# A change to a kernel

A Trainium2 kernel in Tile for eight cores. Each change is traced through the code before it is run; then its result is given, and at the end why.

## The inputs

From the reference program:

~~~python
kernel_name = 'mk_xattn_ffn_d1_seqx_r4_265d83'
~~~

The reference program's inputs, by name, type and shape, before any split over the cores:

~~~text
x: bfloat16 [16, 128, 256]
ctx_1024: bfloat16 [16, 128, 256]
L0_xattn_igate_kernel: bfloat16 [768, 8]
L0_xattn_igate_bias: bfloat16 [8]
L0_xattn_fgate_kernel: bfloat16 [768, 8]
L0_xattn_fgate_bias: bfloat16 [8]
L0_ffn_switch_w: bfloat16 [256, 8]
L0_ffn_switch_b: bfloat16 [8]
L0_ffn_w1: bfloat16 [8, 256, 1024]
L0_ffn_b1: bfloat16 [8, 1024]
L0_ffn_w2: bfloat16 [8, 1024, 256]
L0_ffn_b2: bfloat16 [8, 256]
~~~

## The kernel

This version passes the check below.

~~~python
import math
from concourse import mybir
from concourse.libnrt import CoreAddress, get_dma_mask_from_physical, logical_to_physical_core_id
A = mybir.AluOpType
AF = mybir.ActivationFunctionType
AX = mybir.AxisListType
F32 = mybir.dt.float32
BF = mybir.dt.bfloat16
U32 = mybir.dt.uint32
I16 = mybir.dt.int16
I32 = mybir.dt.int32
EN = mybir.EngineType
NEG = -1.0e30
def input_shard_spec():
    m = ("core_a", "core_b", "hbm")
    return {"x": (m, None, None), "ctx_1024": (m, None, None)}
def kernel(tc, ins, outs):
    nc = tc.nc
    with (
        tc.sbuf_pool(name="const", bufs=1) as cp,
        tc.sbuf_pool(name="work", bufs=2) as wp,
        tc.psum_pool(name="psT", bufs=2) as ppT,
        tc.psum_pool(name="psL", bufs=4) as ppL,
        tc.psum_pool(name="psQ", bufs=2) as ppQ,
        tc.manual_schedule(engines={EN.PE, EN.Activation, EN.DVE, EN.Pool, EN.SP}),
    ):
        body(tc, nc, ins, outs[0], cp, wp, {"T": ppT, "L": ppL, "Q": ppQ})
def body(tc, nc, ins, out, cp, wp, pools):
    V, S_, G_, P_ = nc.vector, nc.scalar, nc.gpsimd, nc.tensor
    cnt = [0]
    def sb(shape, dt, name):
        return cp.tile(shape, dt, name=name)
    def wk(shape, dt, name, b):
        return wp.tile(shape, dt, name=f"{name}{b}", tag=name)
    def ps(shape, dt, tag):
        cnt[0] += 1
        return pools[tag].tile(shape, dt, tag=tag, name=f"ps{cnt[0]}")
    S_.preload_act_table_set("natural_log_exp_and_others")
    xt = sb([128, 2, 256], BF, "xt")
    ct = sb([128, 2, 256], BF, "ct")
    wg = sb([128, 2, 6, 32], BF, "wg")
    gbr = sb([2, 2, 32], BF, "gbr")
    swb = sb([128, 2, 8], BF, "swb")
    sbb = sb([1, 8], BF, "sbb")
    b1r = sb([64, 128], BF, "b1r")
    b2t = sb([128, 256], BF, "b2t")
    w1t = sb([128, 8, 2, 1024], BF, "w1t")
    w2t = sb([128, 8, 8, 256], BF, "w2t")
    def load(o, i):
        nc.sync.dma_start(out=o, in_=i)
    def load_w1(e):
        load(w1t[:, e], ins["L0_ffn_w1"][e].rearrange("(k p) f -> p k f", p=128))
    def load_w2(e, f0=0, f1=8):
        load(w2t[:, e, f0:f1], ins["L0_ffn_w2"][e].rearrange("(k p) d -> p k d", p=128)[:, f0:f1])
    ones = sb([128, 128], BF, "ones")
    zb = sb([128, 256], BF, "zb")
    onesf = sb([128, 128], F32, "onesf")
    kz = sb([128, 4, 2, 2, 128], BF, "kz")
    vext = sb([128, 2, 8, 41], BF, "vext")
    every = sb([128, 2, 8, 256], BF, "every")
    V.memset(ones[:], 1.0)
    V.memset(zb[:], 0.0)
    NM = sb([128, 128], BF, "NM")
    V.memset(NM[64:128, :], 0.0)
    V.memset(wg[:], 0.0)
    V.memset(gbr[:], 0.0)
    V.memset(onesf[:], 1.0)
    V.memset(vext[:, :, :, 32:33], 1.0)
    V.memset(kz[:].bitcast(U32), 0)
    V.memset(b2t[:], 0.0)
    load(xt[:], ins["x"].rearrange("b p d -> p b d"))
    load(ct[:], ins["ctx_1024"].rearrange("b p d -> p b d"))
    load(wg[:, 0, :, 0:8], ins["L0_xattn_igate_kernel"].rearrange("(k p) h -> p k h", p=128))
    load(wg[:, 1, :, 0:8], ins["L0_xattn_fgate_kernel"].rearrange("(k p) h -> p k h", p=128))
    load_w1(0)
    for g, nm in enumerate(("L0_xattn_igate_bias", "L0_xattn_fgate_bias")):
        load(gbr[g : g + 1, :, 0:8], ins[nm].rearrange("(o h) -> o h", o=1).unsqueeze(1).to_broadcast([1, 2, 8]))
    load(swb[:], ins["L0_ffn_switch_w"].rearrange("(k p) e -> p k e", p=128))
    load_w2(0)
    load(sbb[:], ins["L0_ffn_switch_b"].rearrange("(o e) -> o e", o=1))
    load_w1(1)
    load(b1r[:], ins["L0_ffn_b1"].rearrange("e (k f) -> (e k) f", f=128))
    load(b2t[0:8, :], ins["L0_ffn_b2"][:, :])
    load_w2(1)
    for e in range(2, 6):
        load_w1(e)
        load_w2(e)
    load_w1(6)
    load_w1(7)
    load_w2(6)
    for f in (0, 2, 4, 6):
        load_w2(7, f, f + 2)
    ident = sb([128, 128], BF, "ident")
    G_.affine_select(out=ident[:], in_=ones[:], pattern=[[-1, 128]], compare_op=A.is_equal, fill=0.0, base=0, channel_multiplier=1)
    maskneg = sb([128, 128], BF, "maskneg")
    G_.affine_select(out=maskneg[:], in_=zb[:, 0:128], pattern=[[1, 128]], compare_op=A.is_ge, fill=NEG, base=0, channel_multiplier=-1)
    gsel = sb([2, 2, 128], BF, "gsel")
    G_.affine_select(out=gsel[:], in_=ones[0:2, :].unsqueeze(1).to_broadcast([2, 2, 128]), pattern=[[-1, 2], [0, 128]], compare_op=A.is_equal, fill=0.0, base=0, channel_multiplier=1)
    hmask = sb([128, 4], BF, "hmask")
    G_.affine_select(out=hmask[:], in_=ones[:, 0:4], pattern=[[-32, 4]], compare_op=A.is_ge, fill=0.0, base=0, channel_multiplier=1)
    G_.affine_select(out=hmask[:], in_=hmask[:], pattern=[[32, 4]], compare_op=A.is_ge, fill=0.0, base=31, channel_multiplier=-1)
    ident_f = sb([128, 128], F32, "ident_f")
    G_.affine_select(out=ident_f[:], in_=onesf[:], pattern=[[-1, 128]], compare_op=A.is_equal, fill=0.0, base=0, channel_multiplier=1)
    tri = sb([128, 128], BF, "tri")
    G_.affine_select(out=tri[:], in_=ones[:], pattern=[[1, 128]], compare_op=A.is_ge, fill=0.0, base=0, channel_multiplier=-1)
    esel = sb([128, 4, 128], BF, "esel")
    G_.affine_select(out=esel[:].rearrange("p q (j s) -> p q j s", j=2), in_=ones[:, 0:1].unsqueeze(2).unsqueeze(3).to_broadcast([128, 4, 2, 64]), pattern=[[-2, 4], [-1, 2], [0, 64]], compare_op=A.is_equal, fill=0.0, base=0, channel_multiplier=1)
    b2s = sb([128, 4, 256], BF, "b2s")
    iota = sb([128, 512], I16, "iota")
    iota8 = sb([128, 8], F32, "iota8")
    sel2 = sb([128, 64], BF, "sel2")
    xn = sb([128, 2, 256], BF, "xn")
    st = sb([128, 2, 6], F32, "st")
    mv = sb([128, 2, 2], F32, "mv")
    rs1 = sb([128, 2], F32, "rs1")
    xT = sb([128, 2, 2, 128], BF, "xT")
    kT = sb([128, 2, 2, 128], BF, "kT")
    qT = sb([128, 2, 2, 128], BF, "qT")
    px = ps([128, 2, 2, 128], F32, "T")
    pk = ps([128, 2, 2, 128], BF, "T")
    gp = ps([64, 2, 128], F32, "L")
    pl = [ps([128, 4, 128], F32, "L") for _ in range(3)]
    mneg4 = maskneg[:].unsqueeze(1).to_broadcast([128, 4, 128])
    def warm(n, t):
        for _ in range(n):
            P_.matmul(t, lhsT=zb[:, 0:128], rhs=zb[:], start=True, stop=True)
    def prefill(i):
        P_.matmul(pl[i][:], lhsT=ident[:], rhs=mneg4, start=True, stop=False)
    warm(8, pl[0][:, 0:2, :])
    for b in range(2):
        for k in range(2):
            P_.matmul(px[:, b, k, :], lhsT=xt[:, b, k * 128 : (k + 1) * 128], rhs=ident[:], start=True, stop=True)
    for b in range(2):
        for k in range(2):
            P_.transpose(pk[:, b, k, :], ct[:, b, k * 128 : (k + 1) * 128], ident[:])
    warm(2, pl[0][:, 0:2, :])
    P_.matmul(gp[:], lhsT=zb[0:1, 0:64], rhs=zb[0:1, :], start=True, stop=False)
    for b in range(2):
        V.bn_stats(st[:, b, :], xt[:, b, :])
    for b in range(2):
        V.bn_aggr(mv[:, b, :], st[:, b, :])
    S_.activation(rs1[:], mv[:, :, 1], AF.Ln, bias=1e-5)
    S_.activation(rs1[:], rs1[:], AF.Exp, scale=-0.5)
    S_.copy(xT[:], px[:])
    V.tensor_copy(kT[:], pk[:])
    for b in range(2):
        V.tensor_scalar(out=xn[:, b, :], in0=xt[:, b, :], scalar1=mv[:, b, 0:1], scalar2=rs1[:, b : b + 1], op0=A.subtract, op1=A.mult)
    V.tensor_copy(kz[96:128, 3], kT[96:128])
    G_.tensor_copy(kz[0:32, 0], kT[0:32])
    G_.tensor_copy(kz[32:64, 1], kT[32:64])
    S_.copy(kz[64:96, 2], kT[64:96])
    pq = [ps([128, 2, 128], BF, "T") for _ in range(2)]
    def gate(g, kb, src, last=False):
        for b in range(2):
            P_.matmul(gp[32 * b : 32 * b + 32, g, :], lhsT=wg[:, g, kb, :], rhs=src[:, b, kb % 2, :], start=False, stop=last)
    for kb in (2, 4):
        for g in (1, 0):
            gate(g, kb, kT)
    for b in range(2):
        for k in range(2):
            P_.transpose(pq[b][:, k, :], xn[:, b, k * 128 : (k + 1) * 128], ident[:])
    V.tensor_copy(qT[:, 0], pq[0][:])
    S_.copy(qT[:, 1], pq[1][:])
    for kb in (3, 5):
        for g in (1, 0):
            gate(g, kb, kT)
    P_.matmul(gp[:], lhsT=gbr[:].rearrange("p a b -> p (a b)"), rhs=gsel[:].rearrange("p a b -> p (a b)"), start=False, stop=False)
    for g in (1, 0):
        for kb in (0, 1):
            gate(g, kb, qT, last=(g == 0 and kb == 1))
    V.tensor_tensor(sel2[:], ident[:, 0:64], ident[:, 64:128], op=A.add)
    swm = pl[2][:, 3, 0:8]
    for k in range(2):
        P_.matmul(swm, lhsT=ones[:], rhs=swb[:, k, :], start=(k == 0), stop=(k == 1))
    wbc = sb([128, 4, 8], BF, "wbc")
    swc = sb([128, 8], BF, "swc")
    V.scalar_tensor_tensor(out=wbc[:], in0=swm.unsqueeze(1).to_broadcast([128, 4, 8]), scalar=-1.0 / 256.0, in1=hmask[:].unsqueeze(2).to_broadcast([128, 4, 8]), op0=A.mult, op1=A.mult)
    V.tensor_scalar(out=swc[:], in0=swm, scalar1=-1.0 / 256.0, scalar2=None, op0=A.mult)
    az = sb([64, 128], F32, "az")
    mz = sb([64, 128], F32, "mz")
    S_.activation(az[:], gp[:, 1, :], AF.Abs)
    S_.activation(az[:], az[:], AF.Exp, scale=-1.0)
    S_.activation(az[:], az[:], AF.Ln, bias=1.0)
    V.tensor_scalar(out=mz[:], in0=gp[:, 1, :], scalar1=0.0, scalar2=None, op0=A.min)
    wbd = sb([128, 2, 4, 8], BF, "wbd")
    for k in range(2):
        G_.tensor_tensor(wbd[:, k], swb[:, k, :].unsqueeze(1).to_broadcast([128, 4, 8]), hmask[:].unsqueeze(2).to_broadcast([128, 4, 8]), op=A.mult)
    for b in range(2):
        G_.tensor_copy(vext[:, b, :, 0:32], ct[:, b, :].rearrange("p (h d) -> p h d", d=32))
    qks = sb([128, 4, 4, 128], BF, "qks")
    pqk = []
    def qk(b, half):
        t = ps([128, 4, 128], F32, "Q")
        pqk.append(t)
        for h in range(4):
            P_.matmul(t[:, h, :], lhsT=kz[:, h, b, half, :], rhs=qT[:, b, half, :], start=True, stop=True)
    def qkev(i):
        S_.activation(qks[:, i], pqk[i][:], AF.Copy, scale=1.0 / math.sqrt(32.0))
    qk(0, 0)
    qk(0, 1)
    prefill(0)
    prefill(1)
    prefill(2)
    pv = ps([128, 5, 32], F32, "T")
    for b in range(2):
        for k in range(2):
            P_.matmul(pv[:, 2 * b + k, :], lhsT=kT[:, b, k, :], rhs=wbd[:, k].rearrange("p a b -> p (a b)"), start=True, stop=False)
            P_.matmul(pv[:, 2 * b + k, :], lhsT=kT[:, b, k, :], rhs=wbc[:].rearrange("p a b -> p (a b)"), start=False, stop=True)
    pw = pv[:, 4, :].rearrange("p (a e) -> p a e", e=8)
    for b in range(2):
        for k in range(2):
            P_.matmul(pw[:, b, :], lhsT=xT[:, b, k, :], rhs=swb[:, k, :], start=(k == 0), stop=False)
            P_.matmul(pw[:, b, :], lhsT=xT[:, b, k, :], rhs=swc[:], start=False, stop=(k == 1))
    P_.matmul(pw[:, 2, :], lhsT=ones[0:1, :], rhs=sbb[:], start=True, stop=True)
    tp = sb([128, 2, 9, 8], F32, "tp")
    sbr = sb([128, 8], F32, "sbr")
    qkev(0)
    qkev(1)
    qk(1, 0)
    qk(1, 1)
    cs = sb([64, 128], F32, "cs")
    g = sb([64, 128], F32, "g")
    M = sb([64, 128], F32, "M")
    Gt = sb([128, 128], BF, "Gt")
    cm = sb([64, 128], F32, "cm")
    V.tensor_tensor_scan(cs[:], mz[:], az[:], 0.0, op0=A.add, op1=A.subtract)
    V.tensor_tensor(g[:], gp[:, 0, :], cs[:], op=A.subtract)
    S_.copy(Gt[0:64, :], g[:])
    qkev(2)
    qkev(3)
    V.tensor_tensor_scan(M[:], g[:], g[:], -3.0e38, op0=A.max, op1=A.max)
    V.tensor_scalar(out=NM[0:64, :], in0=M[:], scalar1=-1.0, scalar2=None, op0=A.mult)
    V.tensor_tensor(Gt[64:128, :], g[:], Gt[0:64, :], op=A.subtract)
    V.tensor_tensor(cm[:], NM[0:64, :], cs[:], op=A.subtract)
    V.tensor_copy(vext[:, :, :, 33:41], pv[:, 0:4, :].rearrange("p (b k) (h e) -> p b (k h) e", b=2, e=8))
    V.tensor_copy(tp[:, :, 8, :], pw[:, 0:2, :])
    V.tensor_copy(sbr[:], pw[:, 2, :])
    CT = [wk([128, 8, 128], BF, "CT", b) for b in range(2)]
    E = sb([128, 64], F32, "E")
    D = {}
    def logd(b, half):
        t = pl[2 * b + half]
        h0 = 32 * b + 4 * half
        for h in range(4):
            P_.matmul(t[:, h, :], lhsT=ident[:, h0 + h : h0 + h + 1].to_broadcast([128, 128]), rhs=NM[:], start=False, stop=False)
        P_.matmul(t[:], lhsT=Gt[:], rhs=sel2[:, h0 : h0 + 4].unsqueeze(2).to_broadcast([128, 4, 128]), start=False, stop=True)
    def expd(b, half):
        D[b, half] = wk([128, 4, 128], BF, "D", f"{b}{half}")
        S_.activation(D[b, half][:], pl[2 * b + half][:], AF.Exp)
    def cmul(b, half):
        V.tensor_tensor(CT[b][:, 4 * half : 4 * half + 4, :], qks[:, 2 * b + half], D[b, half][:], op=A.mult)
    pn = {}
    def num(b, heads):
        if b not in pn:
            pn[b] = ps([128, 8, 41], F32, "T")
        for h in heads:
            P_.matmul(pn[b][:, h, :], lhsT=CT[b][:, h, :], rhs=vext[:, b, h, :], start=True, stop=True)
    G_.iota(iota[:], pattern=[[1024, 8], [1, 64]], base=1, channel_multiplier=0)
    G_.iota(iota8[:], pattern=[[1, 8]], base=0, channel_multiplier=0, allow_small_or_imprecise_dtypes=True)
    G_.memset(every[:].bitcast(U32), 0)
    x1 = sb([128, 2, 256], BF, "x1")
    xn2 = sb([128, 2, 256], BF, "xn2")
    ab, nmean, nT, sq, ss, n1, vv, hn, mv2, st2, rs2, nb2, tr = ({} for _ in range(13))
    lg, m8, i8, nm, ix, p1, pc = ({} for _ in range(7))
    oh = sb([128, 2, 8], BF, "oh")
    S = sb([128, 2, 512], BF, "S")
    es = sb([128, 2], F32, "es")
    prob = sb([128, 2], F32, "prob")
    phl = sb([128, 2, 2], BF, "phl")
    pslot = sb([128, 4], F32, "pslot")
    def norm_0(b):
        ab[b] = wk([128, 8], F32, "ab", b)
        S_.activation(ab[b][:], pn[b][:, :, 32], AF.Abs)
    def norm_1(b):
        n1[b] = wk([128, 8], F32, "n1", b)
        V.scalar_tensor_tensor(out=n1[b][:], in0=E[:, 32 * b : 32 * b + 8], scalar=1e18, in1=ab[b][:], op0=A.min, op1=A.max)
    def norm_2(b):
        V.scalar_tensor_tensor(out=n1[b][:], in0=n1[b][:], scalar=2e-6, in1=n1[b][:], op0=A.add, op1=A.mult)
    def num_T(b, heads):
        if b not in nT:
            nT[b] = ps([128, 2, 128], F32, "Q")
        for h in heads:
            r = 32 * (h % 4)
            P_.matmul(nT[b][r : r + 32, h // 4, :], lhsT=vext[:, b, h, 0:32], rhs=CT[b][:, h, :], start=True, stop=True)
    def square(b):
        sq[b] = wk([128, 2, 128], BF, "sq", b)
        S_.activation(sq[b][:], nT[b][:], AF.Square)
    def sum_squares(b):
        ss[b] = ps([128, 8], F32, "L")
        for k in range(2):
            P_.matmul(ss[b][:, 4 * k : 4 * k + 4], lhsT=sq[b][:, k, :], rhs=hmask[:], start=True, stop=True)
    def norm_3(b):
        vv[b] = wk([128, 8], F32, "vv", b)
        V.scalar_tensor_tensor(out=vv[b][:], in0=ss[b][:], scalar=1e6 / 32.0, in1=n1[b][:], op0=A.mult, op1=A.add)
    def norm_4(b):
        S_.activation(vv[b][:], vv[b][:], AF.Ln, scale=1e-6, bias=1e-18)
        S_.activation(vv[b][:], vv[b][:], AF.Exp, scale=-0.5)
    def res_a(b):
        hn[b] = wk([128, 8, 32], BF, "hn", b)
        V.tensor_tensor(hn[b][:], pn[b][:, :, 0:32], vv[b][:].unsqueeze(2).to_broadcast([128, 8, 32]), op=A.mult)
    def res_b(b, eng):
        eng.tensor_tensor(x1[:, b, :], hn[b][:].rearrange("p h d -> p (h d)"), xt[:, b, :], op=A.add)
    def stat_1(b):
        st2[b] = wk([128, 6], F32, "st2", b)
        V.bn_stats(st2[b][:], x1[:, b, :])
    def stat_2(b):
        mv2[b] = wk([128, 2], F32, "mv2", b)
        V.bn_aggr(mv2[b][:], st2[b][:])
        rs2[b] = wk([128, 1], F32, "rs2", b)
        S_.activation(rs2[b][:], mv2[b][:, 1:2], AF.Ln, bias=1e-5)
        S_.activation(rs2[b][:], rs2[b][:], AF.Exp, scale=-0.5)
    def stat_a(b):
        sm = wk([128, 2], F32, "sm", b)
        jx = wk([128, 256], BF, "jx", b)
        S_.activation(jx[:], x1[:, b, :], AF.Identity, accum_out=sm[:, 0:1])
        S_.activation(jx[:], x1[:, b, :], AF.Square, accum_out=sm[:, 1:2])
        nmean[b] = wk([128, 2], F32, "nmean", b)
        rs2[b] = wk([128, 1], F32, "rs2", b)
        G_.tensor_scalar(out=nmean[b][:, 0:1], in0=sm[:, 0:1], scalar1=-1.0 / 256.0, scalar2=0.0, op0=A.mult, op1=A.add)
        G_.tensor_scalar(out=nmean[b][:, 1:2], in0=sm[:, 0:1], scalar1=nmean[b][:, 0:1], scalar2=256e-5, op0=A.mult, op1=A.add)
        S_.activation(rs2[b][:], sm[:, 1:2], AF.Ln, bias=nmean[b][:, 1:2])
        S_.activation(rs2[b][:], rs2[b][:], AF.Exp, scale=-0.5, bias=math.log(16.0))
    def rout_1(b):
        V.tensor_tensor(tp[:, b, 0:8, :], pn[b][:, :, 33:41], vv[b][:].unsqueeze(2).to_broadcast([128, 8, 8]), op=A.mult)
    def rout_2(b):
        tr[b] = wk([128, 8], F32, "tr", b)
        V.tensor_reduce(tr[b][:], tp[:, b].rearrange("p h e -> p e h"), axis=AX.X, op=A.add)
    def rout_5(b):
        lg[b] = wk([128, 8], F32, "lg", b)
        V.scalar_tensor_tensor(out=lg[b][:], in0=tr[b][:], scalar=rs2[b][:], in1=sbr[:], op0=A.mult, op1=A.add)
    def rout_6(b):
        m8[b] = wk([128, 8], F32, "m8", b)
        V.max(m8[b][:], lg[b][:])
    def rout_7(b):
        i8[b] = wk([128, 8], U32, "i8", b)
        V.max_index(i8[b][:], m8[b][:], lg[b][:])
    def rout_8(b):
        V.tensor_scalar(out=oh[:, b, :], in0=iota8[:], scalar1=i8[b][:, 0:1], scalar2=None, op0=A.is_equal)
    def pool_a(b):
        nm[b] = wk([128, 1], F32, "nm", b)
        G_.tensor_scalar(out=nm[b][:], in0=m8[b][:, 0:1], scalar1=-1.0, scalar2=0.0, op0=A.mult, op1=A.add)
    def slot_0(b):
        ix[b] = wk([128, 1], F32, "ix", b)
        V.tensor_scalar(out=ix[b][:], in0=i8[b][:, 0:1], scalar1=1024.0, scalar2=None, op0=A.mult)
    def pexp(b):
        ex = wk([128, 8], F32, "ex", b)
        S_.activation(ex[:], lg[b][:], AF.Exp, bias=nm[b][:], accum_out=es[:, b : b + 1])
    def nbias(b):
        nb2[b] = wk([128, 1], F32, "nb2", b)
        if b in nmean:
            G_.tensor_scalar(out=nb2[b][:], in0=nmean[b][:, 0:1], scalar1=rs2[b][:], scalar2=0.0, op0=A.mult, op1=A.add)
        else:
            G_.tensor_scalar(out=nb2[b][:], in0=mv2[b][:, 0:1], scalar1=rs2[b][:], scalar2=-1.0, op0=A.mult, op1=A.mult)
    def xnorm(b):
        S_.activation(xn2[:, b, :], x1[:, b, :], AF.Identity, bias=nb2[b][:], scale=rs2[b][:])
    def rank(b):
        pc[b] = ps([128, 8], F32, "QL"[b])
        for j in range(b):
            P_.matmul(pc[b][:], lhsT=ones[:], rhs=oh[:, j, :], start=(j == 0), stop=False)
        P_.matmul(pc[b][:], lhsT=tri[:], rhs=oh[:, b, :], start=(b == 0), stop=True)
    def slot_1(b):
        p1[b] = wk([128, 1], F32, "p1", b)
        jk = wk([128, 8], F32, "jk", b)
        V.scalar_tensor_tensor(out=jk[:], in0=pc[b][:], scalar=1.0, in1=oh[:, b, :], op0=A.mult, op1=A.mult, accum_out=p1[b][:])
    def slot_2(b, lo, hi):
        V.tensor_scalar(out=S[:, b, lo:hi], in0=iota[:, lo:hi], scalar1=ix[b][:], scalar2=p1[b][:], op0=A.subtract, op1=A.is_equal)
    pl.append(ps([128, 4, 128], F32, "L"))
    prefill(3)
    logd(0, 0)
    expd(0, 0)
    logd(0, 1)
    expd(0, 1)
    cmul(0, 0)
    logd(1, 0)
    expd(1, 0)
    cmul(0, 1)
    logd(1, 1)
    expd(1, 1)
    pe = ps([128, 64], F32, "L")
    P_.transpose(pe[:], cm[:], ident_f[0:64, 0:64])
    S_.activation(E[:], pe[:], AF.Exp)
    lower, upper = range(4), range(4, 8)
    num(0, range(8))
    num_T(0, range(8))
    norm_0(0)
    square(0)
    cmul(1, 0)
    num(1, lower)
    num_T(1, lower)
    cmul(1, 1)
    num_T(1, upper)
    sum_squares(0)
    num(1, upper)
    square(1)
    norm_0(1)
    dm = ps([128, 4, 128], F32, "L")
    pb2 = {}
    def bias2(i):
        pb2[i] = ps([128, 2, 256], F32, "L")
        for q in range(2):
            P_.matmul(pb2[i][:, q, :], lhsT=esel[:, 2 * i + q, :], rhs=b2t[:], start=True, stop=True)
    def bias2_copy(i):
        S_.copy(b2s[:, 2 * i : 2 * i + 2, :], pb2[i][:])
    bias2(0)
    sum_squares(1)
    pb = ps([128, 64], BF, "Q")
    P_.transpose(pb[:], b1r[:], ident[0:64, 0:64])
    b1t = sb([128, 64], F32, "b1t")
    bias2(1)
    warm(13, dm[:, 0:2, :])
    norm_1(0)
    norm_2(0)
    norm_3(0)
    norm_4(0)
    norm_1(1)
    norm_2(1)
    bias2_copy(0)
    norm_3(1)
    norm_4(1)
    S_.copy(b1t[:], pb[:])
    res_a(0)
    rout_1(0)
    res_b(0, V)
    stat_a(0)
    res_a(1)
    rout_1(1)
    res_b(1, V)
    rout_2(0)
    stat_1(1)
    rout_2(1)
    stat_2(1)
    acc = [ps([128, 256], F32, "T") for _ in range(2)]
    for b in range(2):
        P_.matmul(acc[b][:], lhsT=ident[:], rhs=x1[:, b, :], start=True, stop=False)
    warm(6, dm[:, 0:2, :])
    rout_5(0)
    nbias(0)
    xnorm(0)
    rout_5(1)
    rout_6(0)
    rout_6(1)
    nbias(1)
    xnorm(1)
    rout_7(0)
    pool_a(0)
    pexp(0)
    rout_7(1)
    rout_8(0)
    rank(0)
    rout_8(1)
    slot_0(0)
    rank(1)
    most = ps([128, 8], F32, "Q")
    for b in range(2):
        P_.matmul(most[:], lhsT=ones[:], rhs=oh[:, b, :], start=(b == 0), stop=(b == 1))
    warm(5, dm[:, 0:2, :])
    mosti = sb([128, 1], I32, "mosti")
    slot_0(1)
    slot_1(0)
    V.tensor_reduce(mosti[:], most[:], axis=AX.X, op=A.max)
    slot_1(1)
    slot_2(0, 0, 128)
    pool_a(1)
    pexp(1)
    bias2_copy(1)
    slot_2(1, 0, 128)
    slot_2(0, 128, 512)
    slot_2(1, 128, 512)
    V.reciprocal(prob[:], es[:])
    G_.tensor_copy(phl[:, :, 0], prob[:])
    G_.tensor_tensor(phl[:, :, 1], prob[:], phl[:, :, 0], op=A.subtract)
    def scatter(So, xs, split):
        for c, (lo, hi) in enumerate(split):
            pd = [ps([128, hi - lo, 64], F32, "Q" if c == 0 else "L") for _ in range(2)]
            for b in range(2):
                for k in range(2):
                    P_.matmul(pd[k][:], lhsT=xn2[:, b, k * 128 : (k + 1) * 128], rhs=So[:, b, 64 * lo : 64 * hi], start=(b == 0), stop=(b == 1))
            if c == 0 and len(split) > 1:
                V.tensor_copy(xs[:, 0, lo:hi], pd[0][:])
            else:
                S_.copy(xs[:, 0, lo:hi], pd[0][:])
            V.tensor_copy(xs[:, 1, lo:hi], pd[1][:])
    def slots_T(So, b):
        t = ps([128, 4, 128], BF, "L")
        for q in range(4):
            P_.transpose(t[:, q, :], So[:, b, q * 128 : (q + 1) * 128], ident[:])
        return t
    def slot_probs(So, pslot):
        pq_ = ps([128, 4, 2], F32, "Q")
        for q in range(4):
            for b in range(2):
                P_.matmul(pq_[:, q, :], lhsT=So[:, b, q * 128 : (q + 1) * 128], rhs=phl[:, b, :], start=(b == 0), stop=(b == 1))
        V.tensor_reduce(pslot[:], pq_[:], axis=AX.X, op=A.add)
        for q in range(4):
            V.tensor_scalar(out=b2p[:, q, :], in0=b2s[:, q, :], scalar1=pslot[:, q : q + 1], scalar2=None, op0=A.mult)
    phs, hT, ysd = {}, {}, {}
    def up(e, xs):
        phs[e] = ps([128, 8, 64], F32, "L")
        for f in range(8):
            for k in range(2):
                P_.matmul(phs[e][:, f, :], lhsT=w1t[:, e, k, f * 128 : (f + 1) * 128], rhs=xs[:, k, e, :], start=(k == 0), stop=(k == 1))
    def act(e, tag=""):
        q, j = divmod(e, 2)
        if j == 0:
            hT[q] = wp.tile([128, 2, 8, 64], BF, name=f"hT{q}{tag}", tag="hT", bufs=3)
        hb = wp.tile([128, 8, 64], F32, name=f"hb{e}{tag}", tag="hb")
        V.tensor_tensor(hb[:], phs[e][:], b1t[:, e * 8 : e * 8 + 8].unsqueeze(2).to_broadcast([128, 8, 64]), op=A.add)
        S_.activation(hT[q][:, j], hb[:], AF.Gelu_apprx_tanh)
    def down(q, pslot, tag="", cols=((0, 256, "Q"),), tail=8, alone=None):
        pys = [ps([128, hi - lo], F32, bank) for lo, hi, bank in cols]
        for fs in (range(tail), range(tail, 8)):
            for py, (lo, hi, _) in zip(pys, cols):
                for f in fs:
                    for j in range(2):
                        P_.matmul(py[64 * j : 64 * j + 64, :], lhsT=hT[q][:, j, f, :], rhs=w2t[:, 2 * q + j, f, lo:hi], start=(f == 0), stop=(f == 7))
        for py, (lo, hi, _) in zip(pys, cols):
            for c in range(lo // 128, hi // 128):
                k = slice(128 * c, 128 * c + 128)
                ysd[q, c] = wp.tile([128, 128], BF, name=f"ys{c}{q}{tag}", tag=f"ys{c}")
                if (q, c) == alone:
                    S_.activation(ysd[q, c][:], py[:, 128 * c - lo : 128 * c + 128 - lo], AF.Copy, scale=pslot[:, q : q + 1])
                    continue
                V.scalar_tensor_tensor(out=ysd[q, c][:], in0=py[:, 128 * c - lo : 128 * c + 128 - lo], scalar=pslot[:, q : q + 1], in1=b2p[:, q, k], op0=A.mult, op1=A.add)
    def combine(q, ST, last=False):
        for c in range(2):
            for b in range(2):
                P_.matmul(acc[b][:, 128 * c : 128 * c + 128], lhsT=ST[:, b, q, :], rhs=ysd[q, c][:], start=False, stop=(last and c == 1))
    xs = sb([128, 2, 8, 64], BF, "xs")
    b2p = sb([128, 4, 256], BF, "b2p")
    ST = sb([128, 2, 4, 128], BF, "ST")
    ot = sb([128, 2, 256], BF, "ot")
    def later_tokens(p):
        t = f"o{p}"
        So = wp.tile([128, 2, 512], BF, name=f"So{p}", tag="So", bufs=1)
        xso = wp.tile([128, 2, 8, 64], BF, name=f"xso{p}", tag="xso", bufs=1)
        STo = wp.tile([128, 2, 4, 128], BF, name=f"STo{p}", tag="STo", bufs=1)
        pso = wp.tile([128, 4], F32, name=f"pso{p}", tag="pso", bufs=1)
        pp1 = wp.tile([128, 2], F32, name=f"pp1{p}", tag="pp1", bufs=1)
        for b in range(2):
            V.tensor_scalar(out=pp1[:, b : b + 1], in0=p1[b][:], scalar1=-64.0 * p, scalar2=None, op0=A.add)
            V.tensor_scalar(out=So[:, b, :], in0=iota[:], scalar1=ix[b][:], scalar2=pp1[:, b : b + 1], op0=A.subtract, op1=A.is_equal)
        scatter(So, xso, [(0, 8)])
        for b in range(2):
            S_.copy(STo[:, b], slots_T(So, b)[:])
        slot_probs(So, pso)
        for q in range(4):
            for e in (2 * q, 2 * q + 1):
                up(e, xso)
                act(e, t)
            down(q, pso, t)
            combine(q, STo)
    def all_experts(t):
        S_.preload_act_table(AF.Gelu_apprx_tanh)
        scatter(S, xs, [(0, 2), (2, 8)])
        for e in range(4):
            up(e, xs)
            act(e, t)
        sT = [slots_T(S, b) for b in range(2)]
        up(4, xs)
        act(4, t)
        S_.copy(ST[:, 0], sT[0][:])
        slot_probs(S, pslot)
        up(5, xs)
        act(5, t)
        S_.copy(ST[:, 1], sT[1][:])
        down(0, pslot, t)
        down(1, pslot, t)
        for e in range(6, 8):
            up(e, xs)
            act(e, t)
        combine(0, ST)
        combine(1, ST)
        for b in range(2):
            P_.matmul(acc[b][:, 128:256], lhsT=ST[:, b, 3, :], rhs=b2p[:, 3, 128:256], start=False, stop=False)
        down(2, pslot, t)
        down(3, pslot, t, cols=((0, 128, "Q"), (128, 256, "L")), tail=6, alone=(3, 1))
        combine(2, ST)
        combine(3, ST, last=True)
        S_.copy(ot[:, 0, :], acc[0][:])
        V.tensor_copy(ot[:, 1, :], acc[1][:])
    full = nc.values_load(mosti[0:1, 0:1], engines=[EN.PE, EN.Activation, EN.DVE], skip_runtime_bounds_check_because="only compared")
    with tc.If(full > 64, preferred_fallthrough_block=False) as more:
        for p in range(1, 4):
            later_tokens(p)
        all_experts("m")
    with more.Else():
        all_experts("")
    pieces = [(range(2), range(1, 2)), ([0], range(4, 6)), ([0], range(2, 4)), ([0], range(6, 8)), ([1], range(2, 6)), ([1], range(6, 8))]
    ov = out.rearrange("(r b) p d -> p b r d", r=8)
    with tc.collective(replica_groups=[list(range(8))], shared_outs=[every[:]], sems=len(pieces)) as cc:
        for arm in tc.SwitchCoreId([EN.Pool], n=128):
            me = arm.logical % 8
            phys = [logical_to_physical_core_id(arm.logical - me + r, arm.node_id_4) for r in range(8)]
            dst = CoreAddress.from_physical(phys[0])
            masks = [get_dma_mask_from_physical(p, phys[0]) for p in phys]
            if me == 0:
                cc.wait_entry_barrier(synchronizes=[every[:]])
            if me == 0:
                for sem, (bs, who) in zip(cc.sems, pieces):
                    cc.wait_inc(sem, sum(len(bs) * bin(masks[r]).count("1") for r in who), acquire=[every[:, bs[0] : bs[-1] + 1, who[0] : who[-1] + 1]])
            else:
                for b in range(2):
                    for sem, (bs, who) in zip(cc.sems, pieces):
                        if b in bs and me in who:
                            cc.remote_dma(out_ap=every[:, b, me], in_ap=ot[:, b], remote_sem=sem, pid=dst.pnc, routing_id=dst.rid, dma_engine_mask=masks[me])
    nc.sync.dma_start(out=ov[:, :, 0], in_=ot[:])
    for bs, who in pieces:
        bb, rr = slice(bs[0], bs[-1] + 1), slice(who[0], who[-1] + 1)
        nc.sync.dma_start(out=ov[:, bb, rr], in_=every[:, bb, rr])
~~~

## The check

Each version is built for the chip and then run in the instruction-level simulator with its race detector on. The run must end, and the outputs must be finite and agree with the reference within bounds. A version can fail by a data race, a semaphore race, a deadlock, NaN or inf, wrong values, a read of memory that it has not written, or a refusal by the build. The simulator fills memory that was never written with NaN and refuses most reads of bytes that still belong to an earlier tile. Tile gives a tile its slot at its first write; tiles of one tag take their slots in the order in which the code first writes them, while other ready work may be reordered; a deadlock over slots is found when the kernel is built.

## Change 1, to the kernel above

~~~diff
--- before.py
+++ after.py
@@ -75,8 +75,8 @@
     load_w1(0)
     for g, nm in enumerate(("L0_xattn_igate_bias", "L0_xattn_fgate_bias")):
         load(gbr[g : g + 1, :, 0:8], ins[nm].rearrange("(o h) -> o h", o=1).unsqueeze(1).to_broadcast([1, 2, 8]))
+    load_w2(0)
     load(swb[:], ins["L0_ffn_switch_w"].rearrange("(k p) e -> p k e", p=128))
-    load_w2(0)
     load(sbb[:], ins["L0_ffn_switch_b"].rearrange("(o e) -> o e", o=1))
     load_w1(1)
     load(b1r[:], ins["L0_ffn_b1"].rearrange("e (k f) -> (e k) f", f=128))
@@ -169,24 +169,19 @@
         for kb in (0, 1):
             gate(g, kb, qT, last=(g == 0 and kb == 1))
     V.tensor_tensor(sel2[:], ident[:, 0:64], ident[:, 64:128], op=A.add)
-    swm = pl[2][:, 3, 0:8]
-    for k in range(2):
-        P_.matmul(swm, lhsT=ones[:], rhs=swb[:, k, :], start=(k == 0), stop=(k == 1))
-    wbc = sb([128, 4, 8], BF, "wbc")
-    swc = sb([128, 8], BF, "swc")
-    V.scalar_tensor_tensor(out=wbc[:], in0=swm.unsqueeze(1).to_broadcast([128, 4, 8]), scalar=-1.0 / 256.0, in1=hmask[:].unsqueeze(2).to_broadcast([128, 4, 8]), op0=A.mult, op1=A.mult)
-    V.tensor_scalar(out=swc[:], in0=swm, scalar1=-1.0 / 256.0, scalar2=None, op0=A.mult)
     az = sb([64, 128], F32, "az")
     mz = sb([64, 128], F32, "mz")
     S_.activation(az[:], gp[:, 1, :], AF.Abs)
     S_.activation(az[:], az[:], AF.Exp, scale=-1.0)
     S_.activation(az[:], az[:], AF.Ln, bias=1.0)
     V.tensor_scalar(out=mz[:], in0=gp[:, 1, :], scalar1=0.0, scalar2=None, op0=A.min)
+    for b in range(2):
+        G_.tensor_copy(vext[:, b, :, 0:32], ct[:, b, :].rearrange("p (h d) -> p h d", d=32))
+    G_.iota(iota[:], pattern=[[1024, 8], [1, 64]], base=1, channel_multiplier=0)
+    G_.iota(iota8[:], pattern=[[1, 8]], base=0, channel_multiplier=0, allow_small_or_imprecise_dtypes=True)
     wbd = sb([128, 2, 4, 8], BF, "wbd")
     for k in range(2):
         G_.tensor_tensor(wbd[:, k], swb[:, k, :].unsqueeze(1).to_broadcast([128, 4, 8]), hmask[:].unsqueeze(2).to_broadcast([128, 4, 8]), op=A.mult)
-    for b in range(2):
-        G_.tensor_copy(vext[:, b, :, 0:32], ct[:, b, :].rearrange("p (h d) -> p h d", d=32))
     qks = sb([128, 4, 4, 128], BF, "qks")
     pqk = []
     def qk(b, half):
@@ -201,30 +196,42 @@
     prefill(0)
     prefill(1)
     prefill(2)
+    swm = ps([128, 8], F32, "T")
+    for k in range(2):
+        P_.matmul(swm[:], lhsT=ones[:], rhs=swb[:, k, :], start=(k == 0), stop=(k == 1))
     pv = ps([128, 5, 32], F32, "T")
-    for b in range(2):
-        for k in range(2):
-            P_.matmul(pv[:, 2 * b + k, :], lhsT=kT[:, b, k, :], rhs=wbd[:, k].rearrange("p a b -> p (a b)"), start=True, stop=False)
-            P_.matmul(pv[:, 2 * b + k, :], lhsT=kT[:, b, k, :], rhs=wbc[:].rearrange("p a b -> p (a b)"), start=False, stop=True)
     pw = pv[:, 4, :].rearrange("p (a e) -> p a e", e=8)
-    for b in range(2):
-        for k in range(2):
-            P_.matmul(pw[:, b, :], lhsT=xT[:, b, k, :], rhs=swb[:, k, :], start=(k == 0), stop=False)
-            P_.matmul(pw[:, b, :], lhsT=xT[:, b, k, :], rhs=swc[:], start=False, stop=(k == 1))
-    P_.matmul(pw[:, 2, :], lhsT=ones[0:1, :], rhs=sbb[:], start=True, stop=True)
+    P_.matmul(pv[:].rearrange("p a b -> p (a b)"), lhsT=zb[:, 0:128], rhs=zb[:, 0:160], start=True, stop=False)
+    for b in range(2):
+        for k in range(2):
+            P_.matmul(pw[:, b, :], lhsT=xT[:, b, k, :], rhs=swb[:, k, :], start=False, stop=False)
+    for b in range(2):
+        for k in range(2):
+            P_.matmul(pv[:, 2 * b + k, :], lhsT=kT[:, b, k, :], rhs=wbd[:, k].rearrange("p a b -> p (a b)"), start=False, stop=False)
+    P_.matmul(pw[:, 2, :], lhsT=ones[0:1, :], rhs=sbb[:], start=False, stop=False)
+    wbc = sb([128, 4, 8], BF, "wbc")
+    swc = sb([128, 8], BF, "swc")
     tp = sb([128, 2, 9, 8], F32, "tp")
     sbr = sb([128, 8], F32, "sbr")
     qkev(0)
     qkev(1)
     qk(1, 0)
-    qk(1, 1)
     cs = sb([64, 128], F32, "cs")
     g = sb([64, 128], F32, "g")
     M = sb([64, 128], F32, "M")
     Gt = sb([128, 128], BF, "Gt")
     cm = sb([64, 128], F32, "cm")
     V.tensor_tensor_scan(cs[:], mz[:], az[:], 0.0, op0=A.add, op1=A.subtract)
+    V.scalar_tensor_tensor(out=wbc[:], in0=swm[:].unsqueeze(1).to_broadcast([128, 4, 8]), scalar=-1.0 / 256.0, in1=hmask[:].unsqueeze(2).to_broadcast([128, 4, 8]), op0=A.mult, op1=A.mult)
     V.tensor_tensor(g[:], gp[:, 0, :], cs[:], op=A.subtract)
+    V.tensor_scalar(out=swc[:], in0=swm[:], scalar1=-1.0 / 256.0, scalar2=None, op0=A.mult)
+    for b in range(2):
+        for k in range(2):
+            P_.matmul(pv[:, 2 * b + k, :], lhsT=kT[:, b, k, :], rhs=wbc[:].rearrange("p a b -> p (a b)"), start=False, stop=False)
+    for b in range(2):
+        for k in range(2):
+            P_.matmul(pw[:, b, :], lhsT=xT[:, b, k, :], rhs=swc[:], start=False, stop=(b == 1 and k == 1))
+    qk(1, 1)
     S_.copy(Gt[0:64, :], g[:])
     qkev(2)
     qkev(3)
@@ -255,8 +262,6 @@
             pn[b] = ps([128, 8, 41], F32, "T")
         for h in heads:
             P_.matmul(pn[b][:, h, :], lhsT=CT[b][:, h, :], rhs=vext[:, b, h, :], start=True, stop=True)
-    G_.iota(iota[:], pattern=[[1024, 8], [1, 64]], base=1, channel_multiplier=0)
-    G_.iota(iota8[:], pattern=[[1, 8]], base=0, channel_multiplier=0, allow_small_or_imprecise_dtypes=True)
     G_.memset(every[:].bitcast(U32), 0)
     x1 = sb([128, 2, 256], BF, "x1")
     xn2 = sb([128, 2, 256], BF, "xn2")
@@ -266,8 +271,7 @@
     S = sb([128, 2, 512], BF, "S")
     es = sb([128, 2], F32, "es")
     prob = sb([128, 2], F32, "prob")
-    phl = sb([128, 2, 2], BF, "phl")
-    pslot = sb([128, 4], F32, "pslot")
+    Sp = sb([128, 2, 512], BF, "Sp")
     def norm_0(b):
         ab[b] = wk([128, 8], F32, "ab", b)
         S_.activation(ab[b][:], pn[b][:, :, 32], AF.Abs)
@@ -467,8 +471,8 @@
     slot_2(0, 128, 512)
     slot_2(1, 128, 512)
     V.reciprocal(prob[:], es[:])
-    G_.tensor_copy(phl[:, :, 0], prob[:])
-    G_.tensor_tensor(phl[:, :, 1], prob[:], phl[:, :, 0], op=A.subtract)
+    for b in range(2):
+        G_.tensor_scalar(out=Sp[:, b, :], in0=S[:, b, :], scalar1=prob[:, b : b + 1], scalar2=0.0, op0=A.mult, op1=A.add)
     def scatter(So, xs, split):
         for c, (lo, hi) in enumerate(split):
             pd = [ps([128, hi - lo, 64], F32, "Q" if c == 0 else "L") for _ in range(2)]
@@ -485,14 +489,6 @@
         for q in range(4):
             P_.transpose(t[:, q, :], So[:, b, q * 128 : (q + 1) * 128], ident[:])
         return t
-    def slot_probs(So, pslot):
-        pq_ = ps([128, 4, 2], F32, "Q")
-        for q in range(4):
-            for b in range(2):
-                P_.matmul(pq_[:, q, :], lhsT=So[:, b, q * 128 : (q + 1) * 128], rhs=phl[:, b, :], start=(b == 0), stop=(b == 1))
-        V.tensor_reduce(pslot[:], pq_[:], axis=AX.X, op=A.add)
-        for q in range(4):
-            V.tensor_scalar(out=b2p[:, q, :], in0=b2s[:, q, :], scalar1=pslot[:, q : q + 1], scalar2=None, op0=A.mult)
     phs, hT, ysd = {}, {}, {}
     def up(e, xs):
         phs[e] = ps([128, 8, 64], F32, "L")
@@ -506,7 +502,7 @@
         hb = wp.tile([128, 8, 64], F32, name=f"hb{e}{tag}", tag="hb")
         V.tensor_tensor(hb[:], phs[e][:], b1t[:, e * 8 : e * 8 + 8].unsqueeze(2).to_broadcast([128, 8, 64]), op=A.add)
         S_.activation(hT[q][:, j], hb[:], AF.Gelu_apprx_tanh)
-    def down(q, pslot, tag="", cols=((0, 256, "Q"),), tail=8, alone=None):
+    def down(q, tag="", cols=((0, 256, "Q"),), tail=8, alone=None):
         pys = [ps([128, hi - lo], F32, bank) for lo, hi, bank in cols]
         for fs in (range(tail), range(tail, 8)):
             for py, (lo, hi, _) in zip(pys, cols):
@@ -516,17 +512,17 @@
         for py, (lo, hi, _) in zip(pys, cols):
             for c in range(lo // 128, hi // 128):
                 k = slice(128 * c, 128 * c + 128)
+                pk_ = py[:, 128 * c - lo : 128 * c + 128 - lo]
                 ysd[q, c] = wp.tile([128, 128], BF, name=f"ys{c}{q}{tag}", tag=f"ys{c}")
                 if (q, c) == alone:
-                    S_.activation(ysd[q, c][:], py[:, 128 * c - lo : 128 * c + 128 - lo], AF.Copy, scale=pslot[:, q : q + 1])
-                    continue
-                V.scalar_tensor_tensor(out=ysd[q, c][:], in0=py[:, 128 * c - lo : 128 * c + 128 - lo], scalar=pslot[:, q : q + 1], in1=b2p[:, q, k], op0=A.mult, op1=A.add)
+                    S_.copy(ysd[q, c][:], pk_)
+                else:
+                    V.tensor_tensor(ysd[q, c][:], pk_, b2s[:, q, k], op=A.add)
     def combine(q, ST, last=False):
         for c in range(2):
             for b in range(2):
                 P_.matmul(acc[b][:, 128 * c : 128 * c + 128], lhsT=ST[:, b, q, :], rhs=ysd[q, c][:], start=False, stop=(last and c == 1))
     xs = sb([128, 2, 8, 64], BF, "xs")
-    b2p = sb([128, 4, 256], BF, "b2p")
     ST = sb([128, 2, 4, 128], BF, "ST")
     ot = sb([128, 2, 256], BF, "ot")
     def later_tokens(p):
@@ -534,20 +530,20 @@
         So = wp.tile([128, 2, 512], BF, name=f"So{p}", tag="So", bufs=1)
         xso = wp.tile([128, 2, 8, 64], BF, name=f"xso{p}", tag="xso", bufs=1)
         STo = wp.tile([128, 2, 4, 128], BF, name=f"STo{p}", tag="STo", bufs=1)
-        pso = wp.tile([128, 4], F32, name=f"pso{p}", tag="pso", bufs=1)
+        Spo = wp.tile([128, 2, 512], BF, name=f"Spo{p}", tag="Spo", bufs=1)
         pp1 = wp.tile([128, 2], F32, name=f"pp1{p}", tag="pp1", bufs=1)
         for b in range(2):
             V.tensor_scalar(out=pp1[:, b : b + 1], in0=p1[b][:], scalar1=-64.0 * p, scalar2=None, op0=A.add)
             V.tensor_scalar(out=So[:, b, :], in0=iota[:], scalar1=ix[b][:], scalar2=pp1[:, b : b + 1], op0=A.subtract, op1=A.is_equal)
         scatter(So, xso, [(0, 8)])
         for b in range(2):
-            S_.copy(STo[:, b], slots_T(So, b)[:])
-        slot_probs(So, pso)
+            V.tensor_scalar(out=Spo[:, b, :], in0=So[:, b, :], scalar1=prob[:, b : b + 1], scalar2=None, op0=A.mult)
+            S_.copy(STo[:, b], slots_T(Spo, b)[:])
         for q in range(4):
             for e in (2 * q, 2 * q + 1):
                 up(e, xso)
                 act(e, t)
-            down(q, pso, t)
+            down(q, t)
             combine(q, STo)
     def all_experts(t):
         S_.preload_act_table(AF.Gelu_apprx_tanh)
@@ -555,25 +551,24 @@
         for e in range(4):
             up(e, xs)
             act(e, t)
-        sT = [slots_T(S, b) for b in range(2)]
+        sT = [slots_T(Sp, b) for b in range(2)]
         up(4, xs)
         act(4, t)
         S_.copy(ST[:, 0], sT[0][:])
-        slot_probs(S, pslot)
         up(5, xs)
         act(5, t)
         S_.copy(ST[:, 1], sT[1][:])
-        down(0, pslot, t)
-        down(1, pslot, t)
+        down(0, t)
+        down(1, t)
         for e in range(6, 8):
             up(e, xs)
             act(e, t)
         combine(0, ST)
         combine(1, ST)
         for b in range(2):
-            P_.matmul(acc[b][:, 128:256], lhsT=ST[:, b, 3, :], rhs=b2p[:, 3, 128:256], start=False, stop=False)
-        down(2, pslot, t)
-        down(3, pslot, t, cols=((0, 128, "Q"), (128, 256, "L")), tail=6, alone=(3, 1))
+            P_.matmul(acc[b][:, 128:256], lhsT=ST[:, b, 3, :], rhs=b2s[:, 3, 128:256], start=False, stop=False)
+        down(2, t)
+        down(3, t, cols=((0, 128, "Q"), (128, 256, "L")), tail=6, alone=(3, 1))
         combine(2, ST)
         combine(3, ST, last=True)
         S_.copy(ot[:, 0, :], acc[0][:])
~~~

### Trace

1. Diff, in order.
- Loads: `load_w2(0)` now precedes the `swb` load.
- The `swm` block, with `wbc` and `swc`, leaves its place before `az`. `swm` no longer lives in `pl[2][:, 3, 0:8]`.
- Pool order: the `vext` copies, `iota` and `iota8` come before `wbd`.
- `swm` becomes its own [128, 8] PSUM tile of tag "T". `pv` opens with one zero matmul over 160 columns and everything after accumulates. The `wbc`/`swc` products move behind `qk(1, 0)`, and `qk(1, 1)` goes behind them.
- `phl` and `pslot` give way to `Sp` [128, 2, 512], written on Pool.
- `slot_probs` is removed, with its "Q" tile, `b2p` and `pso`. `down` loses the `pslot` parameter.
- `down` adds `b2s` unscaled, or copies for `alone`. `later_tokens` gains `Spo`. `all_experts` transposes `Sp`, and the extra bias matmul uses `b2s`.

2. Loads. Does any reader of `swb` depend on queue position? Its readers are the `swm` matmuls, the `wbd` multiplies and the `pw` matmuls, all later in the code, and Tile draws their waits from the access. Only lateness changes. Closed.

3. Tag "T", two slots. First writes now run `px, pk, pq0, pq1, swm, pv, pn0, pn1, acc0, acc1`.
- `swm` needs `pq[0]` freed by `V.tensor_copy(qT[:, 0], pq[0][:])`; `pv` needs `S_.copy(qT[:, 1], pq[1][:])`. Both are issued before the scores.
- `pn[0]` needs `swm` freed. Its last reader is the `swc` line on DVE, ahead of `num(0, range(8))`.
- `pn[1]` needs `pv` freed by the `vext`, `tp` and `sbr` copies, also ahead of `num(1, lower)`.
- `acc` still waits for the last reads of `pn`, `rout_1`. No tile waits on an instruction queued behind its own first write.

4. Tag "L", four slots. First writes were `pl0, gp, pl2, pl1`; they are now `pl0, gp, pl1, pl2`, because `swm` no longer opens `pl[2]`. Could `prefill(3)` be stuck? It needs a fifth tile's slot, and `gp` supplies it: its last reader is `V.tensor_tensor(g[:], gp[:, 0, :], ...)`, issued earlier. `pl[0]` is not freed until `expd(0, 0)`, so the slot must be `gp`'s, which is free regardless of the order of `pl1` and `pl2`. The next, `pe`, takes `pl[0]`'s. Closed.

5. A cycle between queues, followed by hand around the moved block.
- PE: `qk(0,0)`, `qk(0,1)`, prefills, `swm`, zero matmul, `pw` with `swb`, `pv` with `wbd`, `pw[:, 2]`, `qk(1,0)`, `wbc` products, `swc` products, `qk(1,1)`.
- DVE: `sel2`, `mz`, scan, `wbc`, `g`, `swc`, later `M`.
- Activation: `az` three times, `qkev(0)`, `qkev(1)`, `Gt`, `qkev(2)`, `qkev(3)`.
The scan waits on `az`, which waits on `gp`, complete on PE earlier. `wbc` waits on `swm`, earlier on PE. `qk(1,0)` waits on `qkev(0)`, which waits only on `qk(0,0)`. The `wbc` products wait on DVE, which waits on nothing behind them. `Gt` waits on `g`. `qkev(3)` waits on `qk(1,1)`, which needs `qkev(1)`, issued before `Gt`. `wbd` on Pool waits on `swb` and `hmask` only. All arrows point backward.

6. PSUM accumulation in `pv`. The opener `P_.matmul(pv[:]..., lhsT=zb[:, 0:128], rhs=zb[:, 0:160], start=True, stop=False)` writes 5*32 = 160 fp32 columns, 640 bytes, in one bank on 128 partitions. The Trainium skill's PSUM page says a first matmul clears the bits of the whole bank over its quadrants and sets the bits of the columns it writes. So all 160 columns hold 0 with bits set, and every later `start=False` adds. No second `start=True` enters that bank: `pw[:, 2, :]` now has `start=False` too.
By index: `pv` column block 0 gets kT·wbd[0] then kT·wbc; block 3 gets the same for b=1, k=1. `pw[:, 0]` gets two `swb` terms and two `swc` terms; `pw[:, 2]` gets the bias row on zeros. The sums match the old ones.

7. Are reads of `pv` before a stop possible? The final `stop=(b == 1 and k == 1)` matmul is in the code before `V.tensor_copy(vext[:, :, :, 33:41], pv[:, 0:4, :]...)`. The same PSUM page says the last flag has no observable effect, and bank reads here follow all writes. `swm` and `pv` are distinct live tiles, hence distinct banks, so DVE reading `swm` does not meet PE writing `pv`.

8. `wbc` and `swc`: `in0=swm[:].unsqueeze(1).to_broadcast(...)` is the sole PSUM input beside `hmask` in SBUF. Both are written before the PE lines that read them. Both now hold the same -1/256 column sums.

9. Pool moves. `vext` columns 0:32 come from `ct`; `iota` and `iota8` have fixed content and their first readers, `rout_8` and `slot_2`, come far later. `every` is still cleared on Pool before the collective's barrier.

10. `Sp`. `G_.tensor_scalar(out=Sp[:, b, :], in0=S[:, b, :], scalar1=prob[:, b : b + 1], scalar2=0.0, ...)` has only SBUF operands, and a pointer scalar with an immediate already occurs in `nmean`. `S[:, b]` is fully written by `slot_2(b, 0, 128)` and `slot_2(b, 128, 512)`; `prob` by the reciprocal just above. Both halves of `Sp` are written outside the If, and the reader `slots_T(Sp, b)` runs on PE in either arm. Pool gains nothing inside the If, so the engines list of `values_load` stays sufficient.

11. Is the algebra kept? `ST[s, t]` = S·prob. The old result was onehot·(pslot·y + pslot·b2); the new one is (prob·onehot)·(y + b2). Each token matches at most one slot, and that slot's `pslot` was its token's `prob`, so they agree. For `(3, 1)`, `S_.copy(ysd[q, c][:], pk_)` omits bias and `rhs=b2s[:, 3, 128:256]` through the scaled `ST[:, b, 3, :]` restores it once. In `later_tokens`, `alone` is None, so bias enters once for all four q. Empty slots have zero ST rows and finite `ysd`.

12. Precision. `prob` was split high and low; it is now rounded once to bf16, up to about 2^-9 relative, on the FFN term only. `ysd` and `ot` are already bf16 with rounding of that size. This alone should not exceed sensible bounds, though the bound is not printed.

13. `down` in detail. Calls `down(0, t)` put `t` in `tag`, as the new signature wants; `cols`, `tail` and `alone` go by keyword. `V.tensor_tensor(ysd[q, c][:], pk_, b2s[:, q, k], op=A.add)` has one PSUM and one SBUF input. `b2s[:, 0:2]` and `b2s[:, 2:4]` come from `bias2_copy(0)` and `bias2_copy(1)`, both before the If. `py` for c=1 in the split is `py[:, 0:128]`: 128-128 = 0, correct.

14. `later_tokens`: `Spo[:, b]` is written on DVE before `slots_T(Spo, b)` transposes it. With one slot, p=2 waits for p=1's transposes, queued earlier on PE. No leftover name survives: `pslot`, `phl`, `b2p`, `pso` have no remaining use.

15. Tag "Q" loses `pq_`. Now `pc[0]`, `most`, `pd` twice, then `down` tiles; each is released by an evacuation preceding the next demand. For "L", `sT` twice then `phs[4]` needs two earlier `phs` freed by `act`, already issued. Space grows by `Sp` and `Spo` and shrinks by `b2p`; negligible.

16. Weighing. No order, slot or bit fault appears. The riskiest new access is the accumulation in `pv` across distant matmuls, closed by the zero opener over all 160 columns. The residual doubt is bf16 `prob`. Forecast: it passes.

Verdict before the run: it passes the check (chance of passing: 89 in 100).

### Result

The version passed the check.

## Why change 1 passed

A near version read memory that it had not written, or went out of bounds:

~~~text
concourse.bass_interp.WorkerFailure: Worker process crashed during simulation: 1 (exit code 1), 2 (exit code 1), 3 (exit code 1), 4 (exit code 1), 5 (exit code 1), 6 (exit code 1), 7 (exit code 1), 8 (exit code 1)
Worker 1 raised RuntimeError: Attempt to read data for sbuf tensor wbc_298 (id: 45) accessed memory that's uninitialized
(The other workers' errors are in this exception's `raised`, and on stderr.)
~~~

From that version to this one (the hunks that bear on the fault; 10 others are left out):

~~~diff
--- before.py
+++ after.py
@@ -200,4 +200,14 @@
     for k in range(2):
         P_.matmul(swm[:], lhsT=ones[:], rhs=swb[:, k, :], start=(k == 0), stop=(k == 1))
+    pv = ps([128, 5, 32], F32, "T")
+    pw = pv[:, 4, :].rearrange("p (a e) -> p a e", e=8)
+    P_.matmul(pv[:].rearrange("p a b -> p (a b)"), lhsT=zb[:, 0:128], rhs=zb[:, 0:160], start=True, stop=False)
+    for b in range(2):
+        for k in range(2):
+            P_.matmul(pw[:, b, :], lhsT=xT[:, b, k, :], rhs=swb[:, k, :], start=False, stop=False)
+    for b in range(2):
+        for k in range(2):
+            P_.matmul(pv[:, 2 * b + k, :], lhsT=kT[:, b, k, :], rhs=wbd[:, k].rearrange("p a b -> p (a b)"), start=False, stop=False)
+    P_.matmul(pw[:, 2, :], lhsT=ones[0:1, :], rhs=sbb[:], start=False, stop=False)
     wbc = sb([128, 4, 8], BF, "wbc")
     swc = sb([128, 8], BF, "swc")
@@ -207,16 +217,4 @@
     qkev(1)
     qk(1, 0)
-    pv = ps([128, 5, 32], F32, "T")
-    for b in range(2):
-        for k in range(2):
-            P_.matmul(pv[:, 2 * b + k, :], lhsT=kT[:, b, k, :], rhs=wbd[:, k].rearrange("p a b -> p (a b)"), start=True, stop=False)
-            P_.matmul(pv[:, 2 * b + k, :], lhsT=kT[:, b, k, :], rhs=wbc[:].rearrange("p a b -> p (a b)"), start=False, stop=True)
-    pw = pv[:, 4, :].rearrange("p (a e) -> p a e", e=8)
-    for b in range(2):
-        for k in range(2):
-            P_.matmul(pw[:, b, :], lhsT=xT[:, b, k, :], rhs=swb[:, k, :], start=(k == 0), stop=False)
-            P_.matmul(pw[:, b, :], lhsT=xT[:, b, k, :], rhs=swc[:], start=False, stop=(k == 1))
-    P_.matmul(pw[:, 2, :], lhsT=ones[0:1, :], rhs=sbb[:], start=True, stop=True)
-    qk(1, 1)
     cs = sb([64, 128], F32, "cs")
     g = sb([64, 128], F32, "g")
@@ -228,4 +226,11 @@
     V.tensor_tensor(g[:], gp[:, 0, :], cs[:], op=A.subtract)
     V.tensor_scalar(out=swc[:], in0=swm[:], scalar1=-1.0 / 256.0, scalar2=None, op0=A.mult)
+    for b in range(2):
+        for k in range(2):
+            P_.matmul(pv[:, 2 * b + k, :], lhsT=kT[:, b, k, :], rhs=wbc[:].rearrange("p a b -> p (a b)"), start=False, stop=False)
+    for b in range(2):
+        for k in range(2):
+            P_.matmul(pw[:, b, :], lhsT=xT[:, b, k, :], rhs=swc[:], start=False, stop=(b == 1 and k == 1))
+    qk(1, 1)
     S_.copy(Gt[0:64, :], g[:])
     qkev(2)
~~~

The most fragile place is the split accumulation in `pv`: the `wbd` and `swb` products run early, the `wbc` and `swc` products only after DVE has produced those operands. Tile draws waits from accesses in code order, so a matmul that reads `wbc` must stand after the line that writes it.

In this version it does: `V.scalar_tensor_tensor(out=wbc[:], ...)` follows the scan, `V.tensor_scalar(out=swc[:], ...)` follows `g`, and only then come the matmuls with `rhs=wbc[:]...` and `rhs=swc[:]`.

The near version had both products inside the `pv` block straight after `qk(1, 0)`, before `cs` is even allocated, with the writes later. Its message names exactly that buffer: `wbc_298`, uninitialized. The unwritten `swc` read stood behind it; the run stopped before showing it.

Splitting the sums over distant matmuls is safe because of the opener `P_.matmul(pv[:]..., rhs=zb[:, 0:160], start=True, stop=False)`. By the PSUM page of the Trainium skill it clears the bank's bits and then sets them on the columns written, all 160 here, so each later `start=False` matmul adds, and no second `start=True` enters the bank.

On a chip. No chip run of this version is shown, and a pass in the simulator leaves that open.

The trace in hindsight. The forecast was right. Step 8 decided it ("Both are written before the PE lines that read them"), with step 6 for the accumulation; the near run confirms step 8's point. Two figures are false, and neither carries the verdict. Step 12's "up to about 2^-9 relative" should be 2^-8, since bf16 keeps 8 significant bits. Step 15's "needs two earlier `phs` freed" should be three: tag "L" has four slots, and `sT[0]`, `sT[1]` and `phs[4]` leave only one for `phs[0]` to `phs[3]`; `act(0)` to `act(3)` are issued before `sT`, so its conclusion stands. Step 11 says "Empty slots have zero ST rows"; `ST[:, b]` is the transpose of `Sp`, so slots are its partitions and an empty slot does give a zero row: that holds. Step 5's three queue lists match the code. Step 12 left open whether bf16 `prob` stays within the unprinted bound; the pass settles it for these inputs. Step 15 called the space change negligible without a sum, and the build accepted it.

To carry over. When an operand's producer is moved later in the code so that other work can run first, check that every matmul reading it moved behind the write, and that no second `start=True` enters the bank and quadrants of an accumulation split this way while it is open.
